# A change to a kernel

A Trainium2 kernel in raw Bass. Each change is traced through the code before it is run; then its result is given, and at the end why.

## The inputs

From the reference program:

~~~python
kernel_name = 'mk_flamingo_gated_d1_seqx_r4_39e51c'
~~~

The reference program's inputs, by name, type and shape:

~~~text
x: float32 [8, 256, 512]
ctx_2048: float32 [8, 256, 512]
g_xattn: float32 [1]
g_ffn: float32 [1]
L0_xattn_ssm_kernel: float32 [32, 512]
L0_xattn_D: float32 [32]
L0_ffn_gate_w: float32 [16, 512]
L0_ffn_w1: float32 [16, 352, 512]
L0_ffn_w2: float32 [16, 512, 352]
L0_ffn_w3: float32 [16, 352, 512]
L0_ffn_sw1: float32 [704, 512]
L0_ffn_sw2: float32 [512, 704]
L0_ffn_sw3: float32 [704, 512]
~~~

## The kernel

This version passes the check below. Parts that the changes do not touch are left out, as marked.

~~~python
from contextlib import ExitStack
from dataclasses import dataclass
import concourse.bass as bass
from concourse import mybir
F32 = mybir.dt.float32
F32R = mybir.dt.float32r
BF16 = mybir.dt.bfloat16
I32 = mybir.dt.int32
U32 = mybir.dt.uint32
ALU = mybir.AluOpType
ACT = mybir.ActivationFunctionType
AX = mybir.AxisListType
P = 128
BATCH, HEADS, HD, L = 8, 32, 8, 512
ROWS = BATCH * HEADS * HD
TILES = ROWS // P
BLOCKS = L // P
PAIRS = HD * (HD + 1) // 2
EXT = HD + HD // 2
GROUPS = 2 * BATCH
PRODROWS = 9
PROD_STEPS = 6
EXPERTS, INTER = 16, 352
SHARED = 2
W13 = BLOCKS * 2 * INTER
ICH = (INTER + P - 1) // P
IPAD = ICH * P
W2 = ICH * L
WROW = W13 + W2
HALF = W13 // 2
SLOT_TILES = (2 * ROWS + EXPERTS * (P - 1)) // P
SLOTS = SLOT_TILES + 1
KV_DVE = 1280
STAGE = SHARED * WROW // TILES
EPS = 1e-5
SKIP = 1 << 20
INFO = 6
FIELDS = 6
LEAD = 11
EVERY = 8
@dataclass(frozen=True)
class Unit:
    n: int
    routed: bool
    i: int
    half: int
    o: int
    @property
    def last(self):
        return self.routed or self.half == SHARED - 1
def phase_two():
    order, rest = [(False, j) for j in range(LEAD)], list(range(LEAD, TILES))
    for s in range(SLOT_TILES):
        order.append((True, s))
        if s % EVERY == EVERY - 1 and rest:
            order.append((False, rest.pop(0)))
    assert not rest
    units = []
    for o, (routed, i) in enumerate(order):
        for half in range(1 if routed else SHARED):
            units.append(Unit(len(units), routed, i, half, o))
    return order, units
ORDER, UNITS = phase_two()
FIRST_R = next(u.n for u in UNITS if u.routed)
N_UNITS = len(UNITS)
ROUTED_AT = {u.i: u.n for u in UNITS if u.routed}
class At:
    def __init__(self, b, a=0, i=None, n=1):
        self.a, self.b, self.i, self.n = (a, b, i, n) if i is not None else (0, b, None, 1)
    def __add__(self, k):
        return At(self.b + k, self.a, self.i, self.n)
    def __sub__(self, k):
        return self + (-k)
    def __mul__(self, k):
        return At(self.b * k, self.a * k, self.i, self.n)
    def half(self):
        assert self.a % 2 == 0
        return At(self.b // 2, self.a // 2, self.i, self.n)
    @property
    def odd(self):
        assert self.a % 2 == 0
        return self.b % 2
    def within(self, low, high):
        ends = {low <= self.b < high, low <= self.b + self.a * (self.n - 1) < high}
        assert len(ends) == 1
        return ends.pop()
    @property
    def v(self):
        return self.b if self.i is None else self.i * self.a + self.b
def wait(eng, sem, count):
    count = count if isinstance(count, At) else At(count)
    if count.i is None and count.b <= 0:
        return
    assert count.b > 0
    eng.wait_ge(sem, count.v)
def view(ap, offset, dims):
    return bass.AP(ap.tensor, ap.offset + offset, [list(ap.ap[0])] + dims)
def program(nc, x, ctx_ext, conv_rows, conv_d, gates, gate_w, weights, out):
    ctx = ExitStack()
    with ctx:
        def sem(name):
            return ctx.enter_context(nc.semaphore(name))
        def sem2(name):
            return [sem(name + "0"), sem(name + "1")]
        def sb(name, shape, dt=F32, stack=ctx):
            return stack.enter_context(nc.sbuf_tensor(name, shape, dt))
        def sb2(name, shape, dt=F32, stack=ctx):
            return [sb(name + "0", shape, dt, stack), sb(name + "1", shape, dt, stack)]
        kpad = [nc.dram_tensor(f"kpad_{n}", (HEADS, 640), F32, kind="Internal").ap() for n in ("hi", "lo")]
        t_rows = nc.dram_tensor("t_rows", (ROWS, L), F32, kind="Internal").ap()
        tT_rows = nc.dram_tensor("tT_rows", (ROWS, L), F32, kind="Internal").ap()
        toeplitz = [bass.AP(k.tensor, 0, [[2 * 640, TILES], [1, P], [640, 2], [1, L]]) for k in kpad]
        x_t = x.rearrange("(t p) l -> t p l", p=P)
        t_t = t_rows.rearrange("(t p) l -> t p l", p=P)
        tT_t = tT_rows.rearrange("(t p) l -> t p l", p=P)
        out_t = out.rearrange("(t p) l -> t p l", p=P)
        ps_conv = [ctx.enter_context(nc.psum_tensor(f"pair{n}", [P, 1024], F32)) for n in range(2)]
        bank = [ps_conv[n // 2][:, n % 2 * 512:n % 2 * 512 + 512] for n in range(4)]
        bank += [ctx.enter_context(nc.psum_tensor(f"bank{n}", [P, 512], F32))[:] for n in range(4, 8)]
        ps_o, ps_q, ps_t, ps_gate = bank[4], bank[5], bank[6], bank[7]
        ps_h, ps_ht, ps_y = [[bank[0], bank[1]], [bank[4], bank[5]]], bank[2], [bank[3], bank[7]]
        ps_rank, ps_total, ps_table = bank[4], bank[5], bank[7]
        ident = sb("ident", [P, P])
        small = sb("small", [P, 8])
        gts = sb("gts", [P, 2])
        hop = sb("hop", [P, 2])
        gw = sb("gw", [P, BLOCKS * EXPERTS])
        shared_hi = sb("shared_hi", [P, SHARED * WROW], F32R)
        shared_lo = sb("shared_lo", [P, SHARED * WROW], F32R)
        logits = sb("logits", [P, TILES * EXPERTS])
        slot_info = sb("slot_info", [P, 3 * SLOTS], I32)
        tile_info = sb("tile_info", [P, INFO * SLOTS], I32)
        own_row = sb("own_row", [P, TILES], I32)
        one = ExitStack()
        cx = sb2("cx", [P, BLOCKS * GROUPS * EXT], F32, one)
        xt = sb2("xt", [P, L], F32, one)
        xn = sb2("xn", [P, L], F32, one)
        stage = sb2("stage", [P, STAGE], F32, one)
        toep_hi, toep_lo = sb2("toep_hi", [P, 2 * L], F32R, one), sb2("toep_lo", [P, 2 * L], F32R, one)
        tT = sb2("tT", [P, L], F32, one)
        t1 = sb2("t1", [P, L], F32, one)
        x2 = sb2("x2", [P, L], F32, one)
        st1, st2 = sb2("st1_", [P, 6], F32, one), sb2("st2_", [P, 6], F32, one)
        mv1, mv2 = sb2("mv1_", [P, 3], F32, one), sb2("mv2_", [P, 3], F32, one)
        sd1, sd2 = sb2("sd1_", [P, 2], F32, one), sb2("sd2_", [P, 2], F32, one)
        kv = sb("kv", [P, BLOCKS * GROUPS * PAIRS], F32, one)
        kv_hi = sb2("kv_hi", [P, BLOCKS * GROUPS * PAIRS], F32R, one)
        kv_lo = sb2("kv_lo", [P, BLOCKS * GROUPS * PAIRS], F32R, one)
        xr = sb2("xr", [P, L], F32, one)
        q = sb2("q", [P, BLOCKS * GROUPS * EXT], F32, one)
        prod = sb2("prod", [P, PRODROWS * P], F32, one)
        krow = sb("krow", [HEADS, 640], F32, one)
        krow_hi, krow_lo = sb("krow_hi", [HEADS, 640], F32R, one), sb("krow_lo", [HEADS, 640], F32R, one)
        drow = sb("drow", [HEADS, 1], F32, one)
        one.close()
        tn = sb2("tn", [P, L])
        tT_hi = sb2("tT_hi", [P, L], F32R)
        tT_lo = sb2("tT_lo", [P, L], F32R)
        hid = sb2("hid", [P, IPAD])
        hT_hi = sb2("hT_hi", [P, IPAD], F32R)
        hT_lo = sb2("hT_lo", [P, IPAD], F32R)
        ys = sb2("ys", [P, L])
        w_hi = [sb("w_hi0", [P, WROW], F32R)]
        w_lo = [sb("w_lo0", [P, WROW], F32R)]
        route = ExitStack()
        io = sb("io", [P, P], F32, route)
        iob = sb("iob", [P, P], BF16, route)
        upper = sb("upper", [P, P], BF16, route)
        ones = sb("ones", [P, P], BF16, route)
        mx = sb("mx", [P, TILES, 8], F32, route)
        mi = sb("mi", [P, TILES, 8], U32, route)
        pick = sb("pick", [P, 2, TILES], F32, route)
        mask = [sb(f"mask{k}", [P, TILES, EXPERTS], F32, route) for k in range(2)]
        both = sb("both", [P, TILES, EXPERTS], BF16, route)
        lex = sb("lex", [P, TILES, EXPERTS + 1], F32, route)
        ssum = sb("ssum", [P, TILES], F32, route)
        wts = sb("wts", [P, 2, TILES], F32, route)
        wres = sb("wres", [P, 2 * TILES], F32, route)
        wpart = sb("wpart", [P, 3, 2 * TILES], BF16, route)
        cum = sb2("cum", [P, TILES, EXPERTS], F32, route)
        cmp = sb("cmp", [P, EXPERTS, TILES], F32, route)
        ntile = sb2("ntile", [P, EXPERTS], F32, route)
        ntile_own = sb("ntile_own", [P, EXPERTS], F32, route)
        slot = sb("slot", [P, 2 * TILES], F32, route)
        sloti = sb("sloti", [P, 3, 2 * TILES], I32, route)
        slotb = sb("slotb", [P, 2, 2 * TILES], BF16, route)
        prow = sb("prow", [P, 2 * TILES], BF16, route)
        trow = sb("trow", [P, 2 * TILES], BF16, route)
        place = sb("place", [P, 2 * TILES, P], BF16, route)
        field = sb("field", [P, 2 * TILES, FIELDS, SLOTS], BF16, route)
        tab = sb("tab", [P, FIELDS, SLOTS], F32, route)
        tcmp = sb("tcmp", [P, SLOTS, EXPERTS], F32, route)
        texp = sb("texp", [P, SLOTS + 1], F32, route)
        tmpf = sb("tmpf", [P, SLOTS], F32, route)
        tnum = sb("tnum", [P, SLOTS], F32, route)
        inum = sb("inum", [P, SLOTS], I32, route)
        route.close()
        w_hi.append(sb("w_hi1", [P, WROW], F32R))
        w_lo.append(sb("w_lo1", [P, WROW], F32R))
        raw = sb("raw", [P, 2 * WROW])
        gates_in = sem("gates_in")
        consts_in, kpad_in, kpad_ok, kpad_out = sem("consts_in"), sem("kpad_in"), sem("kpad_ok"), sem("kpad_out")
        setup_dve, setup_pool, gate_tanh = sem("setup_dve"), sem("setup_pool"), sem("gate_tanh")
        x_in, xr_in, ctx_in, toep_in, stage_in = (sem2(n) for n in ("x_in", "xr_in", "ctx_in", "toep_in", "stage_in"))
        stat1, std1, rstd1, xn_ok = sem("stat1"), sem("std1"), sem("rstd1"), sem("xn_ok")
        q_turned, q_ok, kv_ok = sem("q_turned"), sem("q_ok"), sem("kv_ok")
        kvh_ok, kvl_ok, kvl2_ok = sem("kvh_ok"), sem("kvl_ok"), sem("kvl2_ok")
        krowh_ok, krowl_ok = sem("krowh_ok"), sem("krowl_ok")
        conv_ok, prod_ok, summed = sem("conv_ok"), sem("prod_ok"), sem("summed")
        x2_ok, stat2, std2, rstd2, t_ok = sem("x2_ok"), sem("stat2"), sem("std2"), sem("rstd2"), sem("t_ok")
        t_turned, tT_ok, gate_ok, logits_ok = sem("t_turned"), sem("tT_ok"), sem("gate_ok"), sem("logits_ok")
        shi_ok, slo_ok = sem("shi_ok"), sem("slo_ok")
        x2_out, t_out, tT_out = sem2("x2_out"), sem2("t_out"), sem2("tT_out")
        rt, r_const, r_exp, r_count, r_table = sem("rt"), sem("r_const"), sem("r_exp"), sem("r_count"), sem("r_table")
        r_both, r_tiles, r_places, r_weights = sem("r_both"), sem("r_tiles"), sem("r_places"), sem("r_weights")
        r_fields, r_done = sem("r_fields"), sem("r_done")
        tn_in, row_in = sem2("tn_in"), sem2("row_in")
        tile_turned, tTh_ok, tTl_ok = sem("tile_turned"), sem("tTh_ok"), sem("tTl_ok")
        up_ok, silu_ok, hid_ok = sem("up_ok"), sem("silu_ok"), sem("hid_ok")
        hid_turned, hTh_ok, hTl_ok, down_ok = sem("hid_turned"), sem("hTh_ok"), sem("hTl_ok"), sem("down_ok")
        y_ok = sem("y_ok")
        raw_in = [sem2("rawA_in"), sem2("rawB_in"), sem2("rawC_in")]
        hi_ok = [sem("hiA_ok"), sem("hiB_ok"), sem("hiC_ok")]
        lo_ok = [sem("loA_ok"), sem("loB_ok"), sem("loC_ok")]
        added, hid_zero = sem2("added"), sem("hid_zero")
        PIECE = [(0, HALF), (HALF, W13), (W13, WROW)]
        block = ctx.enter_context(nc.Block())
        def pairs(eng, turn):
            for t in range(3):
                turn(At(t))
            n = (TILES - 4) // 2
            with eng.Fori(0, n) as i:
                for o in (3, 4):
                    turn(At(o, 2, i, n))
            turn(At(TILES - 1))
        FREE_H = 8
        def unit(n):
            return UNITS[n] if 0 <= n < N_UNITS else None
        def fills_at(n):
            u, out = unit(n), []
            if n == 0:
                out.append(2)
            if u and u.last:
                out.append(u.o + 3)
            return [o for o in out if o < len(ORDER)]
        def prepares_at(n):
            u = unit(n)
            out = [1] if n == 0 else [u.o + 2] if u and u.last else []
            return [o for o in out if o < len(ORDER)]
        def split_up_at(n):
            u = unit(n)
            if n == FIRST_R - 1:
                return 0
            return u.i + 1 if u and u.routed and u.i + 1 < SLOT_TILES else None
        def split_down_at(n):
            u = unit(n - 1)
            return u.i if u and u.routed else None
        def done_at(n):
            u = unit(n - 3)
            return u.o if u and u.last else None
        def tn_count(o):
            return 16 * sum(ORDER[k][0] == ORDER[o][0] for k in range(o % 2, o + 1, 2))
        def last_unit(o):
            return max((u.n for u in UNITS if u.o == o), default=-1)
        def half_of(eng, s):
            return eng.value_load(tile_info[0:1, s * INFO + 2:s * INFO + 3], min_val=0, max_val=WROW)
        def wait_raw(eng, n, s):
            eng.wait_ge(raw_in[n][(s - 1) % 2], 16 * ((s + 1) // 2 if s % 2 else s // 2 + 1))
        def form(eng, t):
            p = t.odd
            wait(eng, kvl2_ok, t)
            if t.within(1, 2):
                eng.wait_ge(kvl_ok, 1)
            wait(eng, ctx_in[p], (t.half() + 1) * 16)
            g, hb = BLOCKS * 2, HD * BATCH
            eng.tensor_tensor(view(kv[:], 0, [[PAIRS * BATCH, g], [hb, 4], [1, hb]]),
                              view(cx[p][:], 0, [[EXT * BATCH, g], [0, 4], [1, hb]]),
                              view(cx[p][:], 0, [[EXT * BATCH, g], [BATCH, 4], [1, hb]]),
                              ALU.mult).then_inc(kv_ok, 1)
            eng.tensor_tensor(view(kv[:], 4 * hb, [[PAIRS * BATCH, g], [1, hb // 2]]),
                              view(cx[p][:], 0, [[EXT * BATCH, g], [1, hb // 2]]),
                              view(cx[p][:], hb // 2, [[EXT * BATCH, g], [1, hb // 2]]),
                              ALU.mult).then_inc(kv_ok, 1)
        def h_bank(n):
            return ps_h[1 if n >= FREE_H and n % 2 else 0]
        def y_bank(o):
            return ps_y[0 if o < LEAD else o % 2]
        R_PICK = 2 + 2 * TILES
        R_EXP = R_PICK + 7
        NK = 2 * TILES
        def field_of(n_):
            return view(field[:], n_ * SLOTS, [[FIELDS * SLOTS, NK], [1, SLOTS]])
        @block.sync
        def _(sp):
# ... lines 295 to 304 left out
            sp.wait_ge(kpad_out, 32)
            shared_t = bass.AP(weights.tensor, EXPERTS * P * WROW, [[P * STAGE, TILES], [STAGE, P], [1, STAGE]])
            def load(t, which):
                p = t.odd
                if which == "toep":
                    for part, rows in ((toep_hi, toeplitz[0]), (toep_lo, toeplitz[1])):
                        sp.dma_start(part[p][:].bitcast(F32).rearrange("p (h c) -> p h c", h=2),
                                     rows[bass.ds(t.v, 1)].rearrange("x p h c -> (x p) h c")).then_inc(toep_in[p], 16)
                if which == "ctx":
                    sp.dma_start(cx[p][:], ctx_ext[bass.ds(t.v, 1)].rearrange("x p c -> (x p) c")).then_inc(ctx_in[p], 16)
                if which == "x":
                    sp.dma_start(xt[p][:], x_t[bass.ds(t.v, 1)].rearrange("x p c -> (x p) c")).then_inc(x_in[p], 16)
                if which == "xr":
                    sp.dma_start(xr[p][:], x_t[bass.ds(t.v, 1)].rearrange("x p c -> (x p) c")).then_inc(xr_in[p], 16)
                if which == "stage":
                    sp.dma_start(stage[p][:],
                                 shared_t[bass.ds(t.v, 1)].rearrange("x p c -> (x p) c")).then_inc(stage_in[p], 16)
            load(At(0), "toep")
            load(At(1), "ctx")
# ... lines 324 to 329 left out
            def store(t, which):
                p = t.odd
                to, src, ready, done = {"x2": (out_t, x2, x2_ok, x2_out), "t": (t_t, t1, t_ok, t_out),
                                        "tT": (tT_t, tT, tT_ok, tT_out)}[which]
                wait(sp, ready, t + 1)
                sp.dma_start(to[bass.ds(t.v, 1)].rearrange("x p c -> (x p) c"), src[p][:]).then_inc(done[p], 16)
            def turn(t):
                first, ahead = t.within(0, 1), not t.within(TILES - 2, TILES)
                if ahead:
                    wait(sp, kv_ok, (t + 1) * 2)
# ... lines 340 to 342 left out
                if not first:
                    store(t - 1, "x2")
                    if not t.within(TILES - 1, TILES):
                        load(t + 1, "xr")
                if ahead:
# ... lines 348 to 352 left out
                if ahead:
                    wait(sp, conv_ok, (t + 1) * 8)
                    load(t + 2, "toep")
            turn(At(0))
# ... lines 357 to 362 left out
            def load_rows(o):
                routed, j = ORDER[o]
                if not routed:
                    wait(sp, tTl_ok, o - 1)
                    sp.dma_start(tn[o % 2][:], tT_t[j]).then_inc(tn_in[o % 2], 16)
# ... lines 368 to 379 left out
            def info(s, field, most):
                return sp.value_load(tile_info[0:1, s * INFO + field:s * INFO + field + 1], min_val=0, max_val=most)
            LAST_ROW = (EXPERTS - 1) * P
            def load_next(s, pieces):
                row, new, half = info(s, 3, LAST_ROW), info(s, 4, 1), info(s, 5, WROW)
                for n_ in pieces:
                    a, b = PIECE[n_]
                    wait_raw(sp, n_, s)
                    wait(sp, lo_ok[n_], s)
                    sp.dma_start(raw[:, bass.ds(half + a, b - a)], weights[bass.ds(row, P), a:b],
                                 cond=(new > 0)).then_inc(raw_in[n_][s % 2], 16)
            for n in range(N_UNITS + 3):
# ... lines 392 to 394 left out
                if n == 16:
                    sp.wait_ge(r_done, 1)
                    row = info(0, 0, LAST_ROW)
                    for n_ in range(3):
                        a, b = PIECE[n_]
                        sp.dma_start(raw[:, a:b], weights[bass.ds(row, P), a:b]).then_inc(raw_in[n_][1], 16)
                    load_next(0, (0, 1, 2))
                if u and u.routed and u.i + 1 < SLOT_TILES - 1:
# ... lines 403 to 409 left out
        def _(act):
# ... lines 411 to 414 left out
            def std_x(t):
                wait(act, stat1, (t + 1) * 2)
                act.activation(sd1[t.odd][:, 0:1], mv1[t.odd][:, 1:2], ACT.Sqrt, bias=small[:, 0:1]).then_inc(std1, 1)
            def std_x2(t):
                wait(act, stat2, (t + 1) * 2)
                act.activation(sd2[t.odd][:, 0:1], mv2[t.odd][:, 1:2], ACT.Sqrt, bias=small[:, 0:1]).then_inc(std2, 1)
            def norm_x(t):
                p = t.odd
                wait(act, q_turned, t - 1)
                wait(act, rstd1, (t + 1) * 2)
                act.activation(xn[p][:], xt[p][:], ACT.Identity, bias=mv1[p][:, 2:3],
                               scale=sd1[p][:, 1:2]).then_inc(xn_ok, 1)
            def norm_x2(t):
                p = t.odd
                wait(act, t_out[p], t.half() * 16)
                wait(act, t_turned, t - 1)
                wait(act, rstd2, (t + 1) * 2)
                act.activation(t1[p][:], x2[p][:], ACT.Identity, bias=mv2[p][:, 2:3],
                               scale=sd2[p][:, 1:2]).then_inc(t_ok, 1)
            def q_copy(t):
                p = t.odd
                wait(act, prod_ok, (t - 1) * 4 * PROD_STEPS)
                wait(act, q_turned, t + 1)
                src = ps_q[:].rearrange("p (l c) -> p l c", l=BLOCKS)
                dst = q[p][:].rearrange("p (l c) -> p l c", l=BLOCKS)
                act.activation(dst[:, :, 0:P], src, ACT.Copy).then_inc(q_ok, 1)
                act.activation(dst[:, :, P:], src[:, :, 0:GROUPS * EXT - P], ACT.Copy).then_inc(q_ok, 1)
            def tT_copy(t):
                wait(act, t_turned, t + 1)
                wait(act, tT_out[t.odd], t.half() * 16)
                wait(act, gate_ok, t - 1)
                act.activation(tT[t.odd][:], ps_t[:], ACT.Copy).then_inc(tT_ok, 1)
            def split_kv_hi(t):
                p = t.odd
                wait(act, conv_ok, (t - 1) * 8)
                wait(act, kv_ok, (t + 1) * 2)
                act.activation(kv_hi[p][:], kv[:], ACT.Copy).then_inc(kvh_ok, 1)
            def split_shared(t):
                p = t.odd
                wait(act, stage_in[p], (t.half() + 1) * 16)
                act.activation(shared_hi[:, bass.ds(t.v * STAGE, STAGE)], stage[p][:], ACT.Copy).then_inc(shi_ok, 1)
            act.wait_ge(kpad_ok, 1)
            act.activation(krow_hi[:], krow[:], ACT.Copy).then_inc(krowh_ok, 1)
# ... lines 458 to 476 left out
            def tile_hi(o):
                routed, i = ORDER[o]
                if routed:
                    act.wait_ge(tile_turned, i + 1)
                    src = ps_t
                else:
                    act.wait_ge(tn_in[o % 2], tn_count(o))
                    wait(act, up_ok, last_unit(o - 2) + 1)
                    src = tn[o % 2]
                act.activation(tT_hi[o % 2][:], src[:], ACT.Copy).then_inc(tTh_ok, 1)
# ... lines 487 to 490 left out
            def weigh_out(o):
                routed, i = ORDER[o]
                act.wait_ge(down_ok, last_unit(o) + 1)
                wait(act, added[o % 2], o // 2 * 16)
                by = slot_info[:, 3 * i + 2:3 * i + 3].bitcast(F32) if routed else small[:, 2:3]
                act.activation(ys[o % 2][:], y_bank(o)[:], ACT.Copy, scale=by).then_inc(y_ok, 1)
            for n in range(N_UNITS + 3):
# ... lines 498 to 508 left out
                if (s := split_down_at(n)) is not None:
                    half = half_of(act, s)
                    wait_raw(act, 2, s)
                    if s >= 2:
                        act.wait_ge(down_ok, ROUTED_AT[s - 2] + 1)
                    act.activation(w_hi[s % 2][:, W13:WROW], raw[:, bass.ds(half + W13, W2)],
                                   ACT.Copy).then_inc(hi_ok[2], 1)
                if unit(n):
# ... lines 517 to 534 left out
        def _(dve):
# ... lines 536 to 538 left out
            dve.wait_ge(kpad_in, 32)
            dve.tensor_tensor(krow[:, P - 1:P], krow[:, P - 1:P], drow[:], ALU.add).then_inc(kpad_ok, 1)
            dve.wait_ge(krowh_ok, 1)
            dve.tensor_tensor(krow_lo[:], krow[:], krow_hi[:].bitcast(F32), ALU.subtract).then_inc(krowl_ok, 1)
            def stats(src, st, mv, ok, t):
                p = t.odd
                dve.bn_stats(st[p][:], src[p][:]).then_inc(ok, 1)
                wait(dve, ok, t * 2 + 1)
                dve.tensor_copy(hop[:, 1:2], hop[:, 0:1])
                dve.bn_aggr(mv[p][:, 0:2], st[p][:]).then_inc(ok, 1)
            def stats_x(t):
                wait(dve, x_in[t.odd], (t.half() + 1) * 16)
                stats(xt, st1, mv1, stat1, t)
            def scale_x(t):
                p = t.odd
                wait(dve, std1, t + 1)
                dve.reciprocal(sd1[p][:, 1:2], sd1[p][:, 0:1]).then_inc(rstd1, 1)
                wait(dve, rstd1, t * 2 + 1)
                dve.tensor_scalar(mv1[p][:, 2:3], mv1[p][:, 0:1], sd1[p][:, 1:2], -1.0,
                                  ALU.mult, ALU.mult).then_inc(rstd1, 1)
            def residual(t):
                p = t.odd
                wait(dve, x2_out[p], t.half() * 16)
                wait(dve, xr_in[p], (t.half() + 1) * 16)
                wait(dve, summed, (t + 1) * 4)
                dve.scalar_tensor_tensor(x2[p][:], ps_o[:], small[:, 1:2], xr[p][:],
                                         ALU.mult, ALU.add).then_inc(x2_ok, 1)
                wait(dve, x2_ok, t + 1)
                stats(x2, st2, mv2, stat2, t)
            def scale_x2(t):
                p = t.odd
                wait(dve, std2, t + 1)
                dve.reciprocal(sd2[p][:, 1:2], sd2[p][:, 0:1]).then_inc(rstd2, 1)
                wait(dve, rstd2, t * 2 + 1)
                dve.tensor_scalar(mv2[p][:, 2:3], mv2[p][:, 0:1], sd2[p][:, 1:2], -1.0,
                                  ALU.mult, ALU.mult).then_inc(rstd2, 1)
            def products(t, lb):
                par = lb % 2
                G, HB = GROUPS, HD * BATCH
                for h in range(2):
                    y = ps_conv[par][:, h * 512:h * 512 + 512]
                    qo = lb * GROUPS * EXT + h * BATCH
                    po = h * BATCH
                    qq, pp = q[t.odd][:], prod[par][:]
                    if h == 0:
                        wait(dve, summed, t * 4 + lb - 1)
                        if lb == 0:
                            wait(dve, q_ok, (t + 1) * 2)
                    wait(dve, conv_ok, t * 8 + 2 * lb + h + 1)
                    dve.tensor_tensor(view(pp, po, [[P + G, 4], [G, HD], [1, BATCH]]),
                                      view(y, 0, [[HB, 4], [BATCH, HD], [1, BATCH]]),
                                      view(qq, qo, [[0, 4], [G, HD], [1, BATCH]]), ALU.mult).then_inc(prod_ok, 1)
                    dve.tensor_tensor(view(pp, po + 5 * P, [[P, 3], [G, HD], [1, BATCH]]),
                                      view(y, HB, [[HB, 3], [BATCH, HD], [1, BATCH]]),
                                      view(qq, qo + G, [[G, 3], [G, HD], [1, BATCH]]), ALU.mult).then_inc(prod_ok, 1)
                    dve.tensor_tensor(view(pp, po + 8 * P, [[4 * G, 2], [G, 4], [1, BATCH]]),
                                      view(y, 4 * HB, [[0, 2], [BATCH, 4], [1, BATCH]]),
                                      view(qq, qo + 4 * G, [[4 * G, 2], [G, 4], [1, BATCH]]), ALU.mult).then_inc(prod_ok, 1)
            def split_first_kv():
                dve.wait_ge(kvh_ok, 1)
                dve.tensor_tensor(kv_lo[0][:, 0:KV_DVE], kv[:, 0:KV_DVE], kv_hi[0][:, 0:KV_DVE].bitcast(F32),
                                  ALU.subtract).then_inc(kvl_ok, 1)
            def logits_copy(t):
                wait(dve, gate_ok, t + 1)
                dve.tensor_scalar(logits[:, bass.ds(t.v * EXPERTS, EXPERTS)], ps_gate[:, 0:EXPERTS], 1.0, None,
                                  ALU.mult).then_inc(logits_ok, 1)
            form(dve, At(0))
            stats_x(At(0))
            dve.memset(prod[0][:], 0.0).then_inc(setup_dve, 1)
            scale_x(At(0))
            dve.memset(prod[1][:], 0.0).then_inc(setup_dve, 1)
            split_first_kv()
            dve.wait_ge(gate_tanh, 1)
            dve.wait_ge(setup_dve, 5)
            def turn(t):
                first, last = t.within(0, 1), t.within(TILES - 1, TILES)
                products(t, 0)
                if not first:
                    residual(t - 1)
                if not first and not t.within(1, 2):
                    logits_copy(t - 2)
                products(t, 1)
                if not first:
                    scale_x2(t - 1)
                if not last:
                    stats_x(t + 1)
                products(t, 2)
                if not last:
                    scale_x(t + 1)
                products(t, 3)
            pairs(dve, turn)
            def tile_lo(o):
                dve.wait_ge(tTh_ok, o + 1)
                src = ps_t if ORDER[o][0] else tn[o % 2]
                dve.tensor_tensor(tT_lo[o % 2][:], src[:], tT_hi[o % 2][:].bitcast(F32),
                                  ALU.subtract).then_inc(tTl_ok, 1)
# ... lines 635 to 638 left out
            dve.wait_ge(slo_ok, TILES)
            dve.wait_ge(conv_ok, 8 * TILES)
            dve.memset(hid[0][:, INTER:IPAD], 0.0).then_inc(hid_zero, 1)
            dve.memset(hid[1][:, INTER:IPAD], 0.0).then_inc(hid_zero, 1)
            dve.wait_ge(hid_zero, 2)
            count = [0]
            def did(ins):
                count[0] += 1
                ins.then_inc(rt, 1)
            def chain():
                dve.wait_ge(rt, count[0])
            E_, T_ = EXPERTS, TILES
            def pick_experts(tiles):
                for t in tiles:
                    did(dve.max(mx[:, t, :], logits[:, t * E_:(t + 1) * E_]))
                chain()
                for t in tiles:
                    did(dve.max_index(mi[:, t, :], mx[:, t, :], logits[:, t * E_:(t + 1) * E_]))
            def masks():
                chain()
# ... lines 659 to 662 left out
                for k in range(2):
                    did(dve.tensor_tensor(mask[k][:], view(io[:], 0, [[0, T_], [1, E_]]),
                                          view(pick[:, k, :], 0, [[1, T_], [0, E_]]), ALU.is_equal))
                did(dve.tensor_tensor(lex[:, :, 0:E_], logits[:].rearrange("p (t e) -> p t e", e=E_),
                                      view(mx[:], 0, [[8, T_], [0, E_]]), ALU.subtract))
                did(dve.tensor_tensor(lex[:, :, E_:E_ + 1], mx[:, :, 1:2], mx[:, :, 0:1], ALU.subtract))
                chain()
                did(dve.tensor_tensor(both[:], mask[0][:], mask[1][:], ALU.add))
                assert count[0] == R_EXP
                dve.wait_ge(rt, count[0])
                dve.tensor_copy(hop[:, 1:2], hop[:, 0:1]).then_inc(r_both, 1)
            def softmax_weights():
                dve.wait_ge(r_exp, 1)
                did(dve.tensor_reduce(ssum[:], lex[:, :, 0:E_], AX.X, ALU.add))
                chain()
                did(dve.reciprocal(ssum[:], ssum[:]))
# ... lines 679 to 693 left out
            def rows_of_experts():
                dve.wait_ge(r_count, 1)
                chain()
                did(dve.tensor_copy(cum[0][:], ps_total[:, 0:T_ * E_].rearrange("p (t e) -> p t e", e=E_)))
                for n_ in range(4):
                    d, src, dst = 1 << n_, cum[n_ % 2], cum[1 - n_ % 2]
                    chain()
                    did(dve.tensor_copy(dst[:, 0:d, :], src[:, 0:d, :]))
                    did(dve.tensor_tensor(dst[:, d:, :], src[:, d:, :], src[:, 0:T_ - d, :], ALU.add))
# ... lines 703 to 741 left out
            def tiles_of_choices():
                chain()
                dve.tensor_tensor(field_of(2), view(iob[:], 0, [[0, NK], [1, SLOTS]]),
                                  view(slotb[:, 0, :], 0, [[1, NK], [0, SLOTS]]), ALU.is_equal).then_inc(r_tiles, 1)
            def places(part):
                n, n0 = NK // 4, part * NK // 4
                dve.tensor_tensor(place[:, n0:n0 + n, :], view(iob[:], 0, [[0, n], [1, P]]),
                                  view(slotb[:, 1, :], n0, [[1, n], [0, P]]), ALU.is_equal).then_inc(r_places, 1)
# ... lines 750 to 778 left out
            def experts_behind():
                chain()
                did(dve.tensor_scalar(ntile[0][:], ntile_own[:], -64.0, 64.0, ALU.mult, ALU.add))
                did(dve.tensor_scalar(tnum[:], io[:, 0:SLOTS], float(P), None, ALU.mult))
                chain()
                did(dve.tensor_tensor(ntile[0][:], ntile[0][:], io[:, 0:E_], ALU.add))
                did(dve.tensor_tensor(tcmp[:], view(ntile[1][:], 0, [[0, SLOTS], [1, E_]]),
                                      view(tnum[:], 0, [[1, SLOTS], [0, E_]]), ALU.is_le))
                chain()
                did(dve.tensor_scalar(tcmp[:], tcmp[:], 64.0, None, ALU.mult))
            def next_experts():
                chain()
                did(dve.tensor_tensor(tcmp[:], tcmp[:], view(ntile[0][:], 0, [[0, SLOTS], [1, E_]]), ALU.add))
                chain()
                did(dve.tensor_reduce(tnum[:], tcmp[:], AX.X, ALU.min))
                chain()
                did(dve.tensor_scalar(texp[:, 1:], tnum[:], float(E_), None, ALU.is_lt))
                did(dve.tensor_scalar(ti[:, :, 3], tnum[:], float(E_ - 1), float(P), ALU.min, ALU.mult))
                chain()
                did(dve.tensor_tensor(ti[:, :, 4], texp[:, 1:], tmpf[:], ALU.mult))
# ... lines 799 to 816 left out
            def route(u):
                if u == 1:
                    logits_copy(At(TILES - 1))
                    dve.wait_ge(logits_ok, TILES)
                    dve.wait_ge(r_const, 1)
                    dve.memset(texp[:, 0:1], -1.0).then_inc(rt, 1)
# ... lines 823 to 853 left out
            for n in range(N_UNITS + 3):
                if (s := split_up_at(n)) is not None:
                    half = half_of(dve, s)
                    for n_ in (0, 1):
                        a, b = PIECE[n_]
                        dve.wait_ge(hi_ok[n_], s + 1)
                        dve.tensor_tensor(w_lo[s % 2][:, a:b], raw[:, bass.ds(half + a, b - a)],
                                          w_hi[s % 2][:, a:b].bitcast(F32), ALU.subtract).then_inc(lo_ok[n_], 1)
                if (s := split_down_at(n)) is not None:
                    half = half_of(dve, s)
                    dve.wait_ge(hi_ok[2], s + 1)
                    dve.tensor_tensor(w_lo[s % 2][:, W13:WROW], raw[:, bass.ds(half + W13, W2)],
                                      w_hi[s % 2][:, W13:WROW].bitcast(F32), ALU.subtract).then_inc(lo_ok[2], 1)
                if unit(n):
                    dve.wait_ge(silu_ok, n + 1)
                    dve.tensor_tensor(hid[n % 2][:, 0:INTER], hid[n % 2][:, 0:INTER], h_bank(n)[1][:, 0:INTER],
                                      ALU.mult).then_inc(hid_ok, 1)
                if unit(n - 1):
                    m = n - 1
                    dve.wait_ge(hTh_ok, m + 1)
                    dve.tensor_tensor(hT_lo[m % 2][:], ps_ht[:, 0:IPAD], hT_hi[m % 2][:].bitcast(F32),
                                      ALU.subtract).then_inc(hTl_ok, 1)
                for o in prepares_at(n):
                    tile_lo(o)
                route(n)
        @block.tensor
        def _(pe):
            pe.wait_ge(setup_pool, 2)
            def turn_rows(src, dst, ok):
                for c in range(BLOCKS):
                    last = pe.transpose(dst[:, c * P:(c + 1) * P], src[:, c * P:(c + 1) * P], ident[:])
                last.then_inc(ok, 1)
            def turn_q(t):
                wait(pe, q_ok, t * 2)
                wait(pe, xn_ok, t + 1)
                turn_rows(xn[t.odd], ps_q, q_turned)
            def turn_t(t):
                wait(pe, tT_ok, t)
                wait(pe, t_ok, t + 1)
                turn_rows(t1[t.odd], ps_t, t_turned)
            def gate(t):
                if t.within(0, 1):
                    pe.wait_ge(consts_in, 16)
                wait(pe, logits_ok, t)
                wait(pe, tT_ok, t + 1)
                for c in range(BLOCKS):
                    last = pe.matmul(ps_gate[:, 0:EXPERTS], tT[t.odd][:, c * P:(c + 1) * P],
                                     gw[:, c * EXPERTS:(c + 1) * EXPERTS], start=(c == 0), stop=(c == BLOCKS - 1))
                last.then_inc(gate_ok, 1)
            def conv(t, lb):
                p = t.odd
                n = BATCH * PAIRS
                for h in range(2):
                    if h == 0:
                        if lb == 0:
                            wait(pe, toep_in[p], (t.half() + 1) * 32)
                            if t.within(0, 1):
                                pe.wait_ge(kvl_ok, 1)
                            wait(pe, kvl2_ok, t + 1)
                        wait(pe, prod_ok, (t * 4 + lb - 1) * PROD_STEPS)
                    for mb in range(lb + 1):
                        d = lb - mb
                        o = (mb * 2 + h) * n
                        k = h * L + d * P
                        for m, (w, z) in enumerate(((toep_hi, kv_hi), (toep_hi, kv_lo), (toep_lo, kv_hi))):
                            mm = pe.matmul(ps_conv[lb % 2][:, h * 512:h * 512 + n], w[p][:, k:k + P], z[p][:, o:o + n],
                                           start=(mb == 0 and m == 0), stop=(mb == lb and m == 2))
                    mm.then_inc(conv_ok, 1)
            def sum_rows(t, lb):
                if lb == 0:
                    wait(pe, x2_ok, t)
                wait(pe, prod_ok, (t * 4 + lb + 1) * PROD_STEPS)
                for r in range(PRODROWS):
                    mm = pe.matmul(ps_o[:, lb * P:(lb + 1) * P], prod[lb % 2][:, r * P:(r + 1) * P], ident[:],
                                   is_transpose=True, start=(r == 0), stop=(r == PRODROWS - 1))
                mm.then_inc(summed, 1)
            turn_q(At(0))
            def turn(t):
                first, last = t.within(0, 1), t.within(TILES - 1, TILES)
                conv(t, 0)
                if not first and not t.within(1, 2):
                    gate(t - 2)
                if not first:
                    sum_rows(t - 1, 3)
                conv(t, 1)
                sum_rows(t, 0)
                conv(t, 2)
                sum_rows(t, 1)
                conv(t, 3)
                if not first:
                    turn_t(t - 1)
                if not last:
                    turn_q(t + 1)
                sum_rows(t, 2)
            pairs(pe, turn)
            gate(At(TILES - 2))
            sum_rows(At(TILES - 1), 3)
            def turn_tile(o):
                pe.wait_ge(row_in[o % 2], tn_count(o))
                wait(pe, tTl_ok, o)
                turn_rows(tn[o % 2], ps_t, tile_turned)
            def parts(hi, lo, whi, wlo):
                return (hi, whi), (hi, wlo), (lo, whi)
            def up(u):
                n = u.n
                wait(pe, hid_ok, n if n <= FREE_H else n - 1)
                if u.routed:
                    whi, wlo, f0 = w_hi[u.i % 2], w_lo[u.i % 2], 0
                    pe.wait_ge(lo_ok[0], u.i + 1)
                    pe.wait_ge(lo_ok[1], u.i + 1)
                else:
                    whi, wlo, f0 = shared_hi, shared_lo, u.half * WROW
                    pe.wait_ge(slo_ok, TILES)
                pe.wait_ge(tTl_ok, u.o + 1)
                for c in range(BLOCKS):
                    for k, (a, w) in enumerate(parts(tT_hi[u.o % 2], tT_lo[u.o % 2], whi, wlo)):
                        for n_, dst in enumerate(h_bank(n)):
                            f = f0 + (c * 2 + n_) * INTER
                            mm = pe.matmul(dst[:, 0:INTER], a[:, c * P:(c + 1) * P], w[:, f:f + INTER],
                                           start=(c == 0 and k == 0), stop=(c == BLOCKS - 1 and k == 2))
                mm.then_inc(up_ok, 1)
            def turn_hidden(n):
                wait(pe, hTl_ok, n)
                pe.wait_ge(hid_ok, n + 1)
                for c in range(ICH):
                    last = pe.transpose(ps_ht[:, c * P:(c + 1) * P], hid[n % 2][:, c * P:(c + 1) * P], ident[:])
                last.then_inc(hid_turned, 1)
            def down(u):
                n = u.n
                if u.routed:
                    whi, wlo, f0 = w_hi[u.i % 2], w_lo[u.i % 2], W13
                    pe.wait_ge(lo_ok[2], u.i + 1)
                else:
                    whi, wlo, f0 = shared_hi, shared_lo, u.half * WROW + W13
                if u.routed or u.half == 0:
                    wait(pe, y_ok, u.o if u.o <= LEAD else u.o - 1)
                first, last = u.routed or u.half == 0, u.last
                pe.wait_ge(hTl_ok, n + 1)
                for c in range(ICH):
                    for k, (a, w) in enumerate(parts(hT_hi[n % 2], hT_lo[n % 2], whi, wlo)):
                        mm = pe.matmul(y_bank(u.o)[:], a[:, c * P:(c + 1) * P], w[:, f0 + c * L:f0 + (c + 1) * L],
                                       start=(first and c == 0 and k == 0), stop=(last and c == ICH - 1 and k == 2))
                mm.then_inc(down_ok, 1)
            for n in range(N_UNITS + 3):
                if unit(n):
# ... lines 999 to 1010 left out
                if n == 3:
# ... lines 1012 to 1015 left out
                    pe.matmul(ps_rank[:, 0:TILES * EXPERTS], upper[:], flat, start=True, stop=True)
                    pe.matmul(ps_total[:, 0:TILES * EXPERTS], ones[:], flat, start=True, stop=True).then_inc(r_count, 1)
                if n == 14:
                    pe.wait_ge(r_fields, FIELDS - 1)
                    pe.wait_ge(r_places, 4)
                    for k in range(2 * TILES):
                        mm = pe.matmul(ps_table[:, 0:FIELDS * SLOTS], place[:, k, :],
                                       field[:, k, :, :].rearrange("p f s -> p (f s)"),
                                       start=(k == 0), stop=(k == 2 * TILES - 1))
                    mm.then_inc(r_table, 1)
        @block.gpsimd
        def _(pool):
            pool.iota(slot_info[:, 0:P].bitcast(F32), [[1, P]], base=0, channel_multiplier=-1,
                      allow_small_or_imprecise_dtypes=True).then_inc(setup_pool, 1)
            pool.wait_ge(setup_pool, 1)
            pool.tensor_scalar(ident[:], slot_info[:, 0:P].bitcast(F32), 0.0, None, ALU.is_equal).then_inc(setup_pool, 1)
            def split_shared(t):
                p = t.odd
                o = t * STAGE
                wait(pool, shi_ok, t + 1)
                pool.tensor_tensor(shared_lo[:, bass.ds(o.v, STAGE)], stage[p][:],
                                   shared_hi[:, bass.ds(o.v, STAGE)].bitcast(F32), ALU.subtract).then_inc(slo_ok, 1)
            def split_kv(t):
                wait(pool, kvh_ok, t + 1)
                a = KV_DVE if t.within(0, 1) else 0
                pool.tensor_tensor(kv_lo[t.odd][:, a:], kv[:, a:], kv_hi[t.odd][:, a:].bitcast(F32),
                                   ALU.subtract).then_inc(kvl2_ok, 1)
            split_kv(At(0))
            def turn(t):
                if not t.within(TILES - 1, TILES):
                    form(pool, t + 1)
                split_shared(t)
                if not t.within(TILES - 1, TILES):
                    split_kv(t + 1)
            pairs(pool, turn)
            pool.wait_ge(conv_ok, 8 * TILES)
            pool.wait_ge(summed, 4 * TILES)
            pool.wait_ge(gate_ok, TILES)
            pool.wait_ge(t_ok, TILES)
# ... lines 1055 to 1071 left out
            def gather(o):
                routed, i = ORDER[o]
                if not routed:
                    return
                if i == 0:
                    pool.wait_ge(r_done, 1)
                wait(pool, tTl_ok, o - 1)
                pool.indirect_dma_start(out=tn[o % 2][:], out_offset=None, in_=t_rows,
                                        in_offset=bass.IndirectOffsetOnAxis(ap=slot_info[:, 3 * i:3 * i + 1], axis=0),
                                        bounds_check=ROWS - 1, oob_is_err=False).then_inc(row_in[o % 2], 16)
            def add_out(o):
                routed, i = ORDER[o]
                rows = slot_info[:, 3 * i + 1:3 * i + 2] if routed else own_row[:, i:i + 1]
                pool.wait_ge(y_ok, o + 1)
                if o > 0:
                    pool.wait_ge(added[(o - 1) % 2], ((o - 1) // 2 + 1) * 16)
                pool.indirect_dma_start(out=out, out_offset=bass.IndirectOffsetOnAxis(ap=rows, axis=0),
                                        in_=ys[o % 2][:], in_offset=None, bounds_check=ROWS - 1, oob_is_err=False,
                                        compute_op=ALU.add).then_inc(added[o % 2], 16)
            for n in range(N_UNITS + 3):
                for o in fills_at(n):
# ... lines 1093 to 1101 left out
def kernel(**inputs):
# ... lines 1103 to 1105 left out
    def a(name):
        return np.asarray(inputs[name])
# ... lines 1108 to 1111 left out
    def up(w1, w3):
        w = np.stack([w1, w3], 1).reshape(-1, 2, INTER, BLOCKS, P)
        return w.transpose(0, 4, 3, 1, 2).reshape(-1, P, W13)
    def down(w2):
        w = np.zeros((w2.shape[0], IPAD, L), w2.dtype)
        w[:, :INTER] = w2.transpose(0, 2, 1)
        return w.reshape(-1, ICH, P, L).transpose(0, 2, 1, 3).reshape(-1, P, W2)
# ... lines 1119 to 1135 left out
    aps = [nc.dram_tensor(k, v.shape, mybir.dt.from_np(v.dtype), kind="ExternalInput").ap() for k, v in arrays.items()]
    aps.append(nc.dram_tensor("out_0", (ROWS, L), F32, kind="ExternalOutput").ap())
# ... lines 1138 to 1141 left out
~~~

## The check

Each version is built for the chip and then run in the instruction-level simulator with its race detector on. The run must end, and the outputs must be finite and agree with the reference within bounds. A version can fail by a data race, a semaphore race, a deadlock, NaN or inf, wrong values, a read of memory that it has not written, or a refusal by the build. The simulator fills memory that was never written with NaN and refuses most reads of bytes that still belong to an earlier tile.

## Change 1, to the kernel above

~~~diff
--- before.py
+++ after.py
@@ -18,7 +18,7 @@
 PAIRS = HD * (HD + 1) // 2
 EXT = HD + HD // 2
 GROUPS = 2 * BATCH
-PRODROWS = 9
+PRODROWS = 5
 PROD_STEPS = 6
 EXPERTS, INTER = 16, 352
 SHARED = 2
@@ -117,8 +117,9 @@
         ps_conv = [ctx.enter_context(nc.psum_tensor(f"pair{n}", [P, 1024], F32)) for n in range(2)]
         bank = [ps_conv[n // 2][:, n % 2 * 512:n % 2 * 512 + 512] for n in range(4)]
         bank += [ctx.enter_context(nc.psum_tensor(f"bank{n}", [P, 512], F32))[:] for n in range(4, 8)]
-        ps_o, ps_q, ps_t, ps_gate = bank[4], bank[5], bank[6], bank[7]
+        ps_o, ps_q, ps_t, ps_rows = bank[4], bank[5], bank[6], bank[7]
         ps_h, ps_ht, ps_y = [[bank[0], bank[1]], [bank[4], bank[5]]], bank[2], [bank[3], bank[7]]
+        ps_gate = ps_t[:, 0:EXPERTS]
         ps_rank, ps_total, ps_table = bank[4], bank[5], bank[7]
         ident = sb("ident", [P, P])
         small = sb("small", [P, 8])
@@ -149,6 +150,7 @@
         xr = sb2("xr", [P, L], F32, one)
         q = sb2("q", [P, BLOCKS * GROUPS * EXT], F32, one)
         prod = sb2("prod", [P, PRODROWS * P], F32, one)
+        rows = sb2("rows", [P, L], F32, one)
         krow = sb("krow", [HEADS, 640], F32, one)
         krow_hi, krow_lo = sb("krow_hi", [HEADS, 640], F32R, one), sb("krow_lo", [HEADS, 640], F32R, one)
         drow = sb("drow", [HEADS, 1], F32, one)
@@ -206,7 +208,7 @@
         q_turned, q_ok, kv_ok = sem("q_turned"), sem("q_ok"), sem("kv_ok")
         kvh_ok, kvl_ok, kvl2_ok = sem("kvh_ok"), sem("kvl_ok"), sem("kvl2_ok")
         krowh_ok, krowl_ok = sem("krowh_ok"), sem("krowl_ok")
-        conv_ok, prod_ok, summed = sem("conv_ok"), sem("prod_ok"), sem("summed")
+        conv_ok, prod_ok, rows_ok, summed = sem("conv_ok"), sem("prod_ok"), sem("rows_ok"), sem("summed")
         x2_ok, stat2, std2, rstd2, t_ok = sem("x2_ok"), sem("stat2"), sem("std2"), sem("rstd2"), sem("t_ok")
         t_turned, tT_ok, gate_ok, logits_ok = sem("t_turned"), sem("tT_ok"), sem("gate_ok"), sem("logits_ok")
         shi_ok, slo_ok = sem("shi_ok"), sem("slo_ok")
@@ -588,19 +590,23 @@
                     dve.tensor_tensor(view(pp, po, [[P + G, 4], [G, HD], [1, BATCH]]),
                                       view(y, 0, [[HB, 4], [BATCH, HD], [1, BATCH]]),
                                       view(qq, qo, [[0, 4], [G, HD], [1, BATCH]]), ALU.mult).then_inc(prod_ok, 1)
-                    dve.tensor_tensor(view(pp, po + 5 * P, [[P, 3], [G, HD], [1, BATCH]]),
+                    if h == 0:
+                        wait(dve, rows_ok, t * 4 + lb)
+                    dve.tensor_tensor(view(ps_rows, po, [[P, 3], [G, HD], [1, BATCH]]),
                                       view(y, HB, [[HB, 3], [BATCH, HD], [1, BATCH]]),
                                       view(qq, qo + G, [[G, 3], [G, HD], [1, BATCH]]), ALU.mult).then_inc(prod_ok, 1)
-                    dve.tensor_tensor(view(pp, po + 8 * P, [[4 * G, 2], [G, 4], [1, BATCH]]),
+                    dve.tensor_tensor(view(ps_rows, po + 3 * P, [[4 * G, 2], [G, 4], [1, BATCH]]),
                                       view(y, 4 * HB, [[0, 2], [BATCH, 4], [1, BATCH]]),
                                       view(qq, qo + 4 * G, [[4 * G, 2], [G, 4], [1, BATCH]]), ALU.mult).then_inc(prod_ok, 1)
+                wait(dve, prod_ok, (t * 4 + lb + 1) * PROD_STEPS)
+                dve.tensor_tensor(rows[par][:], ps_rows, prod[par][:, 0:L], ALU.add).then_inc(rows_ok, 1)
             def split_first_kv():
                 dve.wait_ge(kvh_ok, 1)
                 dve.tensor_tensor(kv_lo[0][:, 0:KV_DVE], kv[:, 0:KV_DVE], kv_hi[0][:, 0:KV_DVE].bitcast(F32),
                                   ALU.subtract).then_inc(kvl_ok, 1)
             def logits_copy(t):
                 wait(dve, gate_ok, t + 1)
-                dve.tensor_scalar(logits[:, bass.ds(t.v * EXPERTS, EXPERTS)], ps_gate[:, 0:EXPERTS], 1.0, None,
+                dve.tensor_scalar(logits[:, bass.ds(t.v * EXPERTS, EXPERTS)], ps_gate, 1.0, None,
                                   ALU.mult).then_inc(logits_ok, 1)
             form(dve, At(0))
             stats_x(At(0))
@@ -890,6 +896,7 @@
             def turn_t(t):
                 wait(pe, tT_ok, t)
                 wait(pe, t_ok, t + 1)
+                wait(pe, logits_ok, t)
                 turn_rows(t1[t.odd], ps_t, t_turned)
             def gate(t):
                 if t.within(0, 1):
@@ -897,7 +904,7 @@
                 wait(pe, logits_ok, t)
                 wait(pe, tT_ok, t + 1)
                 for c in range(BLOCKS):
-                    last = pe.matmul(ps_gate[:, 0:EXPERTS], tT[t.odd][:, c * P:(c + 1) * P],
+                    last = pe.matmul(ps_gate, tT[t.odd][:, c * P:(c + 1) * P],
                                      gw[:, c * EXPERTS:(c + 1) * EXPERTS], start=(c == 0), stop=(c == BLOCKS - 1))
                 last.then_inc(gate_ok, 1)
             def conv(t, lb):
@@ -922,9 +929,10 @@
             def sum_rows(t, lb):
                 if lb == 0:
                     wait(pe, x2_ok, t)
-                wait(pe, prod_ok, (t * 4 + lb + 1) * PROD_STEPS)
+                wait(pe, rows_ok, t * 4 + lb + 1)
                 for r in range(PRODROWS):
-                    mm = pe.matmul(ps_o[:, lb * P:(lb + 1) * P], prod[lb % 2][:, r * P:(r + 1) * P], ident[:],
+                    part = (rows if r < BLOCKS else prod)[lb % 2]
+                    mm = pe.matmul(ps_o[:, lb * P:(lb + 1) * P], part[:, r * P:(r + 1) * P], ident[:],
                                    is_transpose=True, start=(r == 0), stop=(r == PRODROWS - 1))
                 mm.then_inc(summed, 1)
             turn_q(At(0))
~~~

### Trace

Step 1. The hunks in order.
- `PRODROWS` 9 to 5: `prod` becomes [128, 640].
- Bank 7 becomes `ps_rows`; `ps_gate` becomes `ps_t[:, 0:EXPERTS]`, in bank 6.
- New SBUF pair `rows`, [128, 512] each.
- New semaphore `rows_ok`.
- `products`: its second and third multiplies write `ps_rows`; a wait on `rows_ok` is added, then a wait on `prod_ok` and an add into `rows[par]`.
- `logits_copy` reads the new `ps_gate`.
- `turn_t` gains `wait(pe, logits_ok, t)`.
- `gate` writes the new `ps_gate`.
- `sum_rows` waits on `rows_ok` and sums four blocks of `rows` and one of `prod`.

Step 2. Is the sum still the same? G=16, P=128, HB=64. The first multiply starts its four blocks at 0, 144, 288 and 432, each 128 columns, so it ends at 559. All nine old rows were added modulo 128. Now columns 0:512 of `prod` are added to `ps_rows`, and r=4 takes `prod[:, 512:640]`. Old rows 5 to 7 go to bank columns 0:384, old row 8 to 384:512. Each old row is counted once and keeps its column modulo 128. Only the grouping of fp32 additions changes.

Step 3. Is every byte written before the add reads it? In `ps_rows`, for h=0 and h=1, offsets 0 and 8 with [[128,3],[16,8],[1,8]] fill 0:384. [[64,2],[16,4],[1,8]] from 384 fills 384:512. In `prod`, the gaps 128:144, 272:288, 416:432 and 560:640 come from `dve.memset(prod[..][:], 0.0)`, and `dve.wait_ge(setup_dve, 5)` precedes the turns. `rows[par]` is wholly written before PE reads it. No byte is left unwritten.

Step 4. Operands. The second and third multiplies read y in PSUM and q in SBUF and write fp32 PSUM. The add reads one PSUM input, `ps_rows`, and SBUF `prod`, and writes SBUF. The Trainium skill's PSUM page allows VectorE one tensor input from PSUM and 4-byte writes. Both rules hold. `bank[7]` is already an AP, so `view` finds `tensor`, `offset` and `ap`. The largest column is 511, inside the bank.

Step 5. Read after write on DVE. Per block `prod_ok` rises by 3 for each h, 6 in all. At t=0, lb=0 the wait is for 6; at lb=1 for 12; at t=5, lb=2 for 23*6=138; at the last block for 4*TILES*6. DVE is the only incrementer, so all writes of the block have completed at the add. Could the next block overwrite `ps_rows` during that add? At t=0, lb=1 the wait is `rows_ok` 1; in the middle it is t*4+lb. It precedes the h=0 write to the bank, and h=1 follows in the same queue. The first use waits for 0, which `wait` returns from early; the loop's `At(3, 2, i, n)` gives b=12, satisfying the assertion.

Step 6. Does PE still read `rows[par]` or `prod[par]` when DVE refills them? For block k=t*4+lb, DVE waits `summed` at k-1, so block k-2, the same parity, is finished. For k=2 that is `summed` 1. This closes both buffers. In the other direction PE waits `rows_ok` k+1. The add follows a wait on all six multiplies, so this also orders `prod[:, 512:640]`, which the add itself does not read.

Step 7. Does the new `rows_ok` order create a cycle? PE runs conv(t,0), sum_rows(t-1,3), conv(t,1), sum_rows(t,0), conv(t,2), sum_rows(t,1), conv(t,3), then sum_rows(t,2). Block (t,0) needs `summed` 4t-1, from sum_rows(t-1,2) in the previous turn. Block (t,1) needs 4t, from sum_rows(t-1,3). Block (t,2) needs sum_rows(t,0), and (t,3) needs sum_rows(t,1). Each lies earlier in PE's queue. At the end, sum_rows(TILES-1,3) waits for 4*TILES, which the last add gives. There is no cycle.

Step 8. Bank 6 now has two uses. In turn t, gate(t-2) writes columns 0:16 after `wait(pe, tT_ok, t + 1)`, there `tT_ok` t-1, so ACT has finished copying tile t-2 out of `ps_t`. DVE then runs logits_copy(t-2). turn_t(t-1) would overwrite those columns, but its new wait asks for `logits_ok` t-1, exactly what logits_copy(t-2) reaches. The following tT_copy(t-1) waits `t_turned` t, hence cannot collide with the DVE read. For t=1 the count is 0; for t=2 it is 1.

Step 9. Can that wait block? In turn t logits_copy(t-2) comes before products(t,1) on DVE. PE reaches turn_t(t-1) after sum_rows(t,1), which already needed products(t,1). The wait is met by then. residual(t-1), ahead of the copy, needs `summed` 4t, which sum_rows(t-1,3) posted.

Step 10. Accumulation bits in bank 6. gate starts with start at c=0, and no transpose stands among its four matmuls. The transposes then overwrite the bank's columns, as repeated tiles over the same `ps_t` already require. The PSUM page of the Trainium skill says a first matmul clears bits and not data, so the earlier copied contents are not involved. Nothing accumulates across the two uses.

Step 11. The tail. The last turn_t and gate calls, and the DVE lines after `pairs`, are left out; the printed lines give no sign that logits_copy(TILES-2) depends on turn_t(TILES-1). gate(TILES-2) is printed ahead of phase two on PE. `logits_copy(At(TILES - 1))` runs at route(1) and is waited through `logits_ok` TILES. The first turn_tile is for o=11, reached after u.o=8, and waits `tTl_ok` 11; DVE gives that long after route(1). Bank 6 is free there.

Step 12. Bank 7 after phase one. `y_bank` uses bank 3 below LEAD; `ps_table` starts at n=14 after `r_places`, DVE work behind all adds, and after `r_fields`. The moved gate result is no longer in bank 7. `ps_rank` and `ps_total` use banks 4 and 5, unchanged.

Step 13. Space and overlays. The pair `prod` falls from 9216 to 5120 bytes, and `rows` adds 4096: 9216 again, so `krow` keeps its address. `rows` lies inside the old `prod` span. Phase-two writers reach that span behind `pool.wait_ge(summed, 4 * TILES)` or DVE order and its waits; the final `summed` follows all reads of `rows` and `prod`. The loop variable `rows` in `load` and the one in `add_out` are local and do not hide the new buffer.

Step 14. No fault found. The riskiest new access is the gate write into bank 6 between two transposes; `wait(pe, tT_ok, t + 1)` in `gate` and `wait(pe, logits_ok, t)` in `turn_t` close its two sides. The remaining doubt is the unprinted tail. The forecast is a pass.

Verdict before the run: it passes the check (chance of passing: 88 in 100).

### Result

The version passed the check. It also gave the right result on a Trainium2 chip.

## Why change 1 passed

A near version failed with a data race:

~~~text
PsumBankConflict: PSUM bank conflict (core 0): PE WRITE(pair1) and the earlier DVE READ(pair1) both use PSUM bank 3, partitions 0-31, and nothing orders them: the earlier instruction is DVE instruction #86 and engine PE is only synchronized with DVE instructions through #80.
Prior Instruction I-8715 : DVE TensorTensor out=[dt.float32@bank7_set+392:[[512, 128], [16, 8], [1, 8]]] in=[dt.float32@pair1_set+768:[[1024, 128], [0, 2], [1, 32]], dt.float32@q1_set+648:[[768, 128], [16, 8], [1, 8]]] op=AluOpType.mult  update:S[prod_ok]++1
[cut]
~~~

From that version to this one:

~~~diff
--- before.py
+++ after.py
@@ -120,5 +120,5 @@
         ps_o, ps_q, ps_t, ps_rows = bank[4], bank[5], bank[6], bank[7]
         ps_h, ps_ht, ps_y = [[bank[0], bank[1]], [bank[4], bank[5]]], bank[2], [bank[3], bank[7]]
-        gate_early, gate_late = ps_conv[1][:, 512 + L - EXPERTS:512 + L], bank[7][:, 0:EXPERTS]
+        ps_gate = ps_t[:, 0:EXPERTS]
         ps_rank, ps_total, ps_table = bank[4], bank[5], bank[7]
         ident = sb("ident", [P, P])
@@ -269,6 +269,4 @@
         def wait_raw(eng, n, s):
             eng.wait_ge(raw_in[n][(s - 1) % 2], 16 * ((s + 1) // 2 if s % 2 else s // 2 + 1))
-        def ps_gate(t):
-            return gate_late if t.within(TILES - 1, TILES) else gate_early
         def form(eng, t):
             p = t.odd
@@ -609,5 +607,5 @@
             def logits_copy(t):
                 wait(dve, gate_ok, t + 1)
-                dve.tensor_scalar(logits[:, bass.ds(t.v * EXPERTS, EXPERTS)], ps_gate(t), 1.0, None,
+                dve.tensor_scalar(logits[:, bass.ds(t.v * EXPERTS, EXPERTS)], ps_gate, 1.0, None,
                                   ALU.mult).then_inc(logits_ok, 1)
             form(dve, At(0))
@@ -899,4 +897,5 @@
                 wait(pe, tT_ok, t)
                 wait(pe, t_ok, t + 1)
+                wait(pe, logits_ok, t)
                 turn_rows(t1[t.odd], ps_t, t_turned)
             def gate(t):
@@ -906,5 +905,5 @@
                 wait(pe, tT_ok, t + 1)
                 for c in range(BLOCKS):
-                    last = pe.matmul(ps_gate(t), tT[t.odd][:, c * P:(c + 1) * P],
+                    last = pe.matmul(ps_gate, tT[t.odd][:, c * P:(c + 1) * P],
                                      gw[:, c * EXPERTS:(c + 1) * EXPERTS], start=(c == 0), stop=(c == BLOCKS - 1))
                 last.then_inc(gate_ok, 1)
~~~

The easiest break is where the gate result sits. In turn t, PE issues `gate(t - 2)` right after `conv(t, 0)`, whose `wait(pe, prod_ok, (t * 4 + lb - 1) * PROD_STEPS)` covers products only through block (t-1,2). DVE may still be reading bank 3 for block (t-1,3).

The near version put the early gate in bank 3, at the end of `ps_conv[1]`. The blamed DVE read fits the third multiply of lb=3, h=1: `pair1_set+768` = 512+4*64, `q1_set+648` = 3*192+8+64, and `bank7_set+392` = 8+384. PE was synchronized through #80 only, and the read is #86. The message does not name the PE instruction; it is likely `gate(0)` in turn 2. Columns 496:512 of the bank lie beyond the 288 that conv uses, but the rule is per bank and quadrant, by the message and the Trainium skill's PSUM page.

Here `ps_gate = ps_t[:, 0:EXPERTS]` puts the gate in bank 6, away from products. ACT's `tT_copy(t-2)` is finished by gate's `wait(pe, tT_ok, t + 1)`, and the previous DVE copy by its `wait(pe, logits_ok, t)`. The new `wait(pe, logits_ok, t)` in `turn_t` holds the next transposes until `logits_copy(t-2)` has read the bank. That wait removed alone was not run.

The trace in hindsight. The forecast was right. Step 8 decided it: `gate(t-2)` waits for `tT_ok` t-1, and `turn_t(t-1)` waits for `logits_ok` t-1, the count that `logits_copy(t-2)` reaches. Step 9 shows that this wait does not block. Steps 5 to 7 close the new `ps_rows` and `rows` reuse; the counts 138 and 4t-1 and the 9216 bytes recount correctly.



Step 11 rested on left-out lines: the tail after `pairs`, and the place where PE calls `turn_tile`, so "reached after u.o=8" is a guess. The pass settles that the tail does not deadlock or race in the simulator. The separate chip run gave the right result.

To carry over. When a result moves into a PSUM bank that has other users, check each other engine's access to that bank and quadrant against a semaphore wait before and after it, even where the columns are disjoint.
